# A change to a kernel

A Trainium2 kernel in raw Bass. Each change is traced through the code before it is run; then its result is given, and at the end why.

## The kernel

This version passes the check below. Lines that stand in the diff are not repeated here, as marked.

~~~python
from contextlib import ExitStack
# ... lines 2 to 7 stand in the diff
P = 128
HEADS = 16
# ... lines 10 to 16 stand in the diff
def build(nc, x, cond, consts, W_q, b_q, W_kv, b_kv, no_op_k, no_op_v, W_proj, b_proj,
          W_z, U_z, C_z, b_z, W_r, U_r, C_r, b_r, W, U, C_, b, out):
    B, T, D = x.shape
    KC = D // P
    G = B // GB
    SLICES = T // TS
    PAIRS = TS // 2
    HD = D // HEADS
    assert B == 64 and KC == 2 and HD * HALF == P and GB * HEADS == P and G == 8
    with ExitStack() as ctx:
        def sb(name, shape, dt=F32):
            return ctx.enter_context(nc.sbuf_tensor(name, shape, dt))
        def sem(name):
            return ctx.enter_context(nc.semaphore(name))
        ps = ctx.enter_context(nc.psum_tensor("ps", [P, 8, 512], F32))
        cst = sb("cst", [P, P + HALF + GB])
        ident = cst[:, 0:P]
        head_mask = cst[:, P:P + HALF]
        batch_mask = cst[:, P + HALF:]
        bias_rows = sb("bias_rows", [BIAS_ROWS, P])
        cond_sb = sb("cond_sb", [B, D])
        wq = sb("wq", [P, KC, D])
        wkv = sb("wkv", [P, KC, 2 * D])
# ... lines 40 to 45 stand in the diff
        condT = sb("condT", [P, KC, B])
        wqT = sb("wqT", [P, 2, D])
        kv_off = sb("kv_off", [P, 4])
        dkv = sb("dkv", [P, 4, B])
        blk = sb("blk", [P, 4, B, HALF])
        dq = sb("dq", [P, KC, G, 2, GB * HALF])
        s_off = sb("s_off", [P, G])
        nproj = sb("nproj", [P, G, D])
        x_off = sb("x_off", [P, KC])
# ... lines 55 to 60 stand in the diff
        r_g = sb("r_g", [P, KC, B])
# ... lines 62 to 71 stand in the diff
        gru_in = sem("gru_in")
        out_done = sem("out_done")
        pe_prep = sem("pe_prep")
        act_prep = sem("act_prep")
        dve_prep = sem("dve_prep")
        turn_ready = sem("turn_ready")
        xT_act = sem("xT_act")
        xT_dve = sem("xT_dve")
        score_ready = sem("score_ready")
        w1_ready = sem("w1_ready")
        w1m_ready = sem("w1m_ready")
        attn_ready = sem("attn_ready")
        x1_ready = sem("x1_ready")
        clean = sem("clean")
        v_ready = sem("v_ready")
        seeded = [sem("seeded_z"), sem("seeded_r"), sem("seeded_c")]
        h_ready = sem("h_ready")
        r_pre = sem("r_pre")
        z_pre = sem("z_pre")
        c_pre = sem("c_pre")
# ... lines 92 to 98 stand in the diff
        yT_ready = sem("yT_ready")
# ... lines 100 to 109 stand in the diff
            sp.dma_start(cst[:], consts).then_inc(small_in, 16)
            sp.dma_start(cond_sb[:], cond).then_inc(small_in, 16)
            for src, at, n in ((b_q, BQ, 2), (no_op_k, NK, 2), (no_op_v, NV, 2), (b_kv, BKV, 4),
                               (b_proj, BP, 2), (b_z, BZ, 2), (b_r, BR, 2), (b, BC, 2)):
                sp.dma_start(bias_rows[at:at + n, :], src).then_inc(small_in, 16)
            for s in range(SLICES):
                if s >= 2:
                    sp.wait_ge(turn_ready, 4 * (s - 1))
                for q in range(2):
                    src = x[:, s * TS:(s + 1) * TS, :].rearrange("b (i q) d -> q b i d", q=2)[q]
# ... lines 120 to 132 stand in the diff
            mm = nc.tensor.matmul
            pe.wait_ge(small_in, 16 * 10)
            for k in range(KC):
                nc.tensor.transpose(ps[:, 0, k * B:(k + 1) * B], cond_sb[:, k * P:(k + 1) * P], ident[0:B, 0:B])
            nc.tensor.transpose(ps[:, 0, 256:256 + BIAS_ROWS], bias_rows[:],
                                ident[0:BIAS_ROWS, 0:BIAS_ROWS]).then_inc(pe_prep, 1)
            pe.wait_ge(attn_in, 16 * 3)
            for j in range(2):
                for k in range(KC):
                    i = nc.tensor.transpose(ps[:, 1, j * D + k * P:j * D + (k + 1) * P],
                                            wq[:, k, j * P:(j + 1) * P], ident)
            i.then_inc(pe_prep, 1)
            pe.wait_ge(dve_prep, 1)
            for o in range(4):
                for k in range(KC):
                    i = mm(ps[:, 2, o * B:(o + 1) * B], wkv[:, k, o * P:(o + 1) * P], condT[:, k, :],
                           start=(k == 0), stop=(k == KC - 1))
            i.then_inc(pe_prep, 1)
            pe.wait_ge(dve_prep, 2)
            for m in range(KC):
                for j in range(2):
                    mm(ps[:, 3, m:m + 1], wp[:, j, m * P:(m + 1) * P], bias[:, NV + j:NV + j + 1],
                       start=(j == 0), stop=(j == 1))
            pe.wait_ge(dve_prep, 5)
            for g in range(G):
                for j in range(2):
                    i = mm(ps[j * 64:(j + 1) * 64, 3, 8 + g:9 + g], blk[:, j, g * GB:(g + 1) * GB, :],
                           bias[:, BQ + j:BQ + j + 1], start=True, stop=True)
            i.then_inc(pe_prep, 1)
            pe.wait_ge(act_prep, 1)
            for k in range(KC):
                for j in range(2):
                    mm(ps[:, 4 + 2 * k + j, :], wqT[:, j, k * P:(k + 1) * P], blk[:, j],
                       start=True, stop=True).then_inc(pe_prep, 1)
            pe.wait_ge(dve_prep, 6)
            for g in range(G):
                if g == 2:
                    pe.wait_ge(act_prep, 1)
                if g == 4:
                    pe.wait_ge(dve_prep, 7)
                for j in range(2):
                    i = mm(ps[j * 64:(j + 1) * 64, g // 2, (g % 2) * D:(g % 2 + 1) * D],
# ... lines 175 to 204 stand in the diff
                            i = mm(bank[:, :, gl * GB:(gl + 1) * GB],
# ... lines 206 to 216 stand in the diff
                for m in range(KC):
                    for k in range(KC):
                        i = mm(ps[:, 7, (g * KC + m) * B:(g * KC + m + 1) * B],
                               w_cond[g][:, k, m * P:(m + 1) * P], condT[:, k, :],
                               start=(k == 0), stop=(k == KC - 1))
            i.then_inc(pe_prep, 1)
            for bank in range(6):
                i = mm(ps[:, bank, :], zeros[:, 0:P], zeros[:], start=True, stop=True)
# ... lines 225 to 288 stand in the diff
                act.dma_start(dst[:], src.rearrange("(k p) n -> p k n", p=P)).then_inc(attn_in, 16)
            for src, dst in ((W_r, w_in[R]), (W_z, w_in[Z]), (W, w_in[C]), (U_r, w_rec[R]),
                             (U_z, w_rec[Z]), (U, w_rec[C])):
                act.dma_start(dst[:], src.rearrange("(k p) n -> p k n", p=P)).then_inc(gru_in, 16)
            act.wait_ge(pe_prep, 2)
            nc.scalar.copy(wqT[:].rearrange("p j c -> p (j c)"), ps[:, 1, :]).then_inc(act_prep, 1)
            act.wait_ge(pe_prep, 6)
            nc.scalar.copy(dq[:, 0, :, 0, :], ps[:, 4].rearrange("p (g n) -> p g n", g=G))
            nc.scalar.copy(dq[:, 0, :, 1, :], ps[:, 5].rearrange("p (g n) -> p g n", g=G)).then_inc(act_prep, 1)
            for n in range(2):
# ... lines 299 to 358 stand in the diff
            def per_column(v, n):
                return v.rearrange("p (c u) -> p c u", u=1).broadcast_to([P, v.shape[1], n])
            nc.vector.memset(zeros[:], 0.0)
            dve.wait_ge(pe_prep, 1)
            nc.vector.tensor_copy(condT[:].rearrange("p k b -> p (k b)"),
                                  ps[:, 0, 0:KC * B]).then_inc(dve_prep, 1)
            nc.vector.tensor_copy(bias[:], ps[:, 0, 256:256 + BIAS_ROWS]).then_inc(dve_prep, 1)
            dve.wait_ge(dve_prep, 2)
            nc.vector.tensor_tensor(kv_off[:], bias[:, BKV:BKV + 4], bias[:, NK:NK + 4],
                                    ALU.subtract).then_inc(dve_prep, 1)
            dve.wait_ge(dve_prep, 3)
            dve.wait_ge(pe_prep, 3)
            nc.vector.tensor_tensor(dkv[:], ps[:, 2, 0:4 * B].rearrange("p (o b) -> p o b", o=4),
                                    per_column(kv_off[:], B), ALU.add).then_inc(dve_prep, 1)
            dve.wait_ge(dve_prep, 4)
            for first in (0, 2):
                for o in (first, first + 1):
                    i = nc.vector.tensor_tensor(
                        blk[:, o], per_column(dkv[:, o], HALF),
                        head_mask.rearrange("p (u h) -> p u h", u=1).broadcast_to([P, B, HALF]), ALU.mult)
                i.then_inc(dve_prep, 1)
            dve.wait_ge(pe_prep, 4)
            nc.vector.tensor_copy(s_off[:], ps[:, 3, 8:8 + G])
            nc.vector.tensor_tensor(x_off[:], ps[:, 3, 0:KC], bias[:, BP:BP + KC],
                                    ALU.add).then_inc(dve_prep, 1)
            dve.wait_ge(pe_prep, 8)
            for j in range(2):
                i = nc.vector.tensor_copy(dq[:, 1, :, j, :], ps[:, 6 + j].rearrange("p (g n) -> p g n", g=G))
            i.then_inc(dve_prep, 1)
            for n in range(2):
                dve.wait_ge(pe_prep, 11 + n)
# ... lines 390 to 458 stand in the diff
        "L1_cond_W_r", "L1_cond_U_r", "L1_cond_C_r", "L1_cond_b_r",
        "L1_cond_W", "L1_cond_U", "L1_cond_C", "L1_cond_b"]
_ROWS = {"b_q", "b_kv", "no_op_k", "no_op_v", "b_proj", "b_z", "b_r", "b"}
def kernel(**inputs):
    import numpy as np
    import concourse.bacc as bacc
    from concourse.bass_utils import run_bass_kernel_spmd
    nc = bacc.Bacc("TRN2", target_bir_lowering=False, num_devices=1)
    arrays, args = {}, []
    def give(name, a):
        a = np.ascontiguousarray(a)
        arrays[name] = a
        return nc.dram_tensor(name, a.shape, mybir.dt.from_np(a.dtype), kind="ExternalInput").ap()
    p = np.arange(P)
    consts = np.concatenate([np.eye(P), p[:, None] // 16 == np.arange(HALF),
                             p[:, None] // HALF % GB == np.arange(GB)], axis=1).astype(np.float32)
    for name in _INS:
        a = np.asarray(inputs[name])
        if name.split("cond_", 1)[-1] in _ROWS:
            a = a.reshape(-1, P)
        args.append(give("in_" + name, a))
        if name == "cond_1024":
            args.append(give("in_consts", consts))
    shape = np.asarray(inputs["x"]).shape
    args.append(nc.dram_tensor("out_0", shape, F32, kind="ExternalOutput").ap())
    build(nc, *args)
    r = run_bass_kernel_spmd(nc, [arrays], core_ids=[0])
    return r.results[0]["out_0"]
~~~

## The check

Each version is built for the chip and then run in the instruction-level simulator with its race detector on. The run must end, and the outputs must be finite and agree with the reference within bounds. A version can fail by a data race, a semaphore race, a deadlock, NaN or inf, wrong values, a read of memory that it has not written, or a refusal by the build. The simulator fills memory that was never written with NaN and refuses most reads of bytes that still belong to an earlier tile.

## Change 1, to the kernel above

~~~diff
--- before.py
+++ after.py
@@ -2,6 +2,7 @@
 import concourse.bass as bass
 from concourse import mybir
 F32 = mybir.dt.float32
+F32R = mybir.dt.float32r
 BF16 = mybir.dt.bfloat16
 ALU = mybir.AluOpType
 ACT = mybir.ActivationFunctionType
@@ -10,7 +11,7 @@
 HALF = 8
 GB = 8
 TS = 16
-UNROLL = 4
+GS = 4
 BQ, NK, NV, BKV, BP, BZ, BR, BC = 0, 2, 4, 6, 10, 12, 14, 16
 BIAS_ROWS = 18
 Z, R, C = 0, 1, 2
@@ -40,6 +41,9 @@
         wp = sb("wp", [P, KC, D])
         w_in = [sb(f"w_in{g}", [P, KC, D]) for g in range(3)]
         w_rec = [sb(f"w_rec{g}", [P, KC, D]) for g in range(3)]
+        w_hi = [sb(f"w_hi{g}", [P, KC, D], F32R) for g in range(3)]
+        w_lo = [sb(f"w_lo{g}", [P, KC, D], F32R) for g in range(3)]
+        u_part = [[sb(f"u{g}_{n}", [P, KC, D], BF16) for n in range(3)] for g in range(3)]
         w_cond = [sb(f"w_cond{g}", [P, KC, D]) for g in range(3)]
         xn = sb("xn", [P, 2, PAIRS, D])
         bias = sb("bias", [P, BIAS_ROWS])
@@ -55,6 +59,8 @@
         vcond = sb("vcond", [P, 3, KC, B])
         zeros = sb("zeros", [P, 512], BF16)
         xT = sb("xT", [P, KC, T, B])
+        x_hi = sb("x_hi", [P, KC, T, B], F32R)
+        x_lo = sb("x_lo", [P, KC, T, B], F32R)
         w1 = sb("w1", [P, G, TS * GB])
         w1m = sb("w1m", [P, G, TS * GB])
         h = sb("h", [P, 2, KC, B])
@@ -62,10 +68,13 @@
         z_g = sb("z_g", [P, KC, B])
         c_g = sb("c_g", [P, KC, B])
         rh = sb("rh", [P, KC, B])
+        h_rest = sb("h_rest", [P, KC, B])
+        h_last = sb("h_last", [P, KC, B], BF16)
+        rh_rest = sb("rh_rest", [P, KC, B])
+        rh_last = sb("rh_last", [P, KC, B], BF16)
         keep = sb("keep", [P, KC, B])
         zc = sb("zc", [P, KC, B])
         y = sb("y", [P, 2, KC, 2, B])
-        o_sb = sb("o_sb", [P, T // 2, D])
         small_in = sem("small_in")
         attn_in = sem("attn_in")
         x_in = [sem(f"x_in{s}") for s in range(SLICES)]
@@ -92,7 +101,15 @@
         r_ready = sem("r_ready")
         z_ready = sem("z_ready")
         c_ready = sem("c_ready")
+        h_rest_ready = sem("h_rest_ready")
+        h_last_ready = sem("h_last_ready")
         rh_ready = sem("rh_ready")
+        rh_rest_ready = sem("rh_rest_ready")
+        rh_last_ready = sem("rh_last_ready")
+        x_hi_ready = sem("x_hi_ready")
+        x_lo_ready = sem("x_lo_ready")
+        split = sem("split")
+        w_split = sem("w_split")
         keep_ready = sem("keep_ready")
         zc_ready = sem("zc_ready")
         y_ready = sem("y_ready")
@@ -100,10 +117,24 @@
         o_ready = sem("o_ready")
         GATE_BANK = {R: 0, Z: 2, C: 4}
         YT_BANK = 6
-        def gate(g, m, u):
-            return ps[:, GATE_BANK[g] + m, u * B:(u + 1) * B]
-        def gate_both(g, u):
-            return ps[:, GATE_BANK[g]:GATE_BANK[g] + KC, u * B:(u + 1) * B]
+        GROUPS = T // GS
+        assert GROUPS % 2 == 0 and GROUPS >= 4
+        def gate(g, m, par, v, n=1):
+            at = (par * GS + v) * B
+            return ps[:, GATE_BANK[g] + m, at:at + n * B]
+        def gate_both(g, par, v, n=1):
+            at = (par * GS + v) * B
+            return ps[:, GATE_BANK[g]:GATE_BANK[g] + KC, at:at + n * B]
+        def top(ap):
+            return ap.bitcast(BF16)[:, 1::2]
+        def pair_of(p):
+            return xT[:, :, bass.ds(2 * p, 2), :].rearrange("p k t b -> p k (t b)")
+        def groups(eng, body):
+            body(0, 0, first=True)
+            with eng.Fori(0, GROUPS // 2 - 1) as i:
+                body(2 * i + 1, 1)
+                body(2 * i + 2, 0)
+            body(GROUPS - 1, 1, last=True)
         block = ctx.enter_context(nc.Block())
         @block.sync
         def _(sp):
@@ -120,13 +151,12 @@
                     sp.dma_start(xn[q * B:(q + 1) * B, s % 2], src).then_inc(x_in[s], 16)
             for src, dst in ((C_r, w_cond[R]), (C_z, w_cond[Z]), (C_, w_cond[C])):
                 sp.dma_start(dst[:], src.rearrange("(k p) n -> p k n", p=P)).then_inc(gru_in, 16)
-            def store(pair):
+            with sp.Fori(0, T // 2) as pair:
                 sp.wait_ge(o_ready, pair + 1)
                 for q in range(2):
-                    dst = out.rearrange("b (i q) d -> q b i d", q=2)[q][:, bass.ds(pair, 1), :]
-                    sp.dma_start(dst, o_sb[q * B:(q + 1) * B, bass.ds(pair, 1), :]).then_inc(out_done, 16)
-            with sp.Fori(0, T // 2) as pair:
-                store(pair)
+                    dst = out.rearrange("b (i q) (k e) -> q b i k e", q=2, k=KC)[q][:, bass.ds(pair, 1)]
+                    src = pair_of(pair)[q * B:(q + 1) * B]
+                    sp.dma_start(dst.rearrange("b i k e -> b (i k) e"), src).then_inc(out_done, 16)
             sp.wait_ge(out_done, 16 * T)
         @block.tensor
         def _(pe):
@@ -175,30 +205,41 @@
                            blk[:, 2 + j, g * GB:(g + 1) * GB, :], wp[:, j, :], start=True, stop=True)
                 if g % 2:
                     i.then_inc(pe_prep, 1)
-            def attention(s, slot):
+            def turn(s):
+                pe.wait_ge(x_in[s], 32)
                 for q in range(4):
-                    (pe.wait_ge(xT_act, 2 * s + q // 2) if q % 2 == 0 else pe.wait_ge(xT_dve, 2 * s + q // 2))
+                    if q == 0 and s == 0:
+                        pe.wait_ge(act_prep, 4)
+                        pe.wait_ge(dve_prep, 10)
+                    elif q % 2 == 0:
+                        pe.wait_ge(xT_act, 2 * s + q // 2)
+                    elif 2 * s + q // 2:
+                        pe.wait_ge(xT_dve, 2 * s + q // 2)
                     for k in range(KC):
                         for p in range(2):
                             i = nc.tensor.transpose(
                                 ps[:, q % 2, k * 256 + p * P:k * 256 + (p + 1) * P],
-                                xn[:, slot, 2 * q + p, k * P:(k + 1) * P], ident)
+                                xn[:, s % 2, 2 * q + p, k * P:(k + 1) * P], ident)
                     i.then_inc(turn_ready, 1)
+            turn(0)
+            for s in range(SLICES):
                 pe.wait_ge(xT_act, 2 * s + 2)
                 pe.wait_ge(xT_dve, 2 * s + 2)
+                if s:
+                    pe.wait_ge(w1_ready, G * s)
                 for g in range(G):
-                    if g == 0:
-                        pe.wait_ge(w1_ready, G * s)
                     for k in range(KC):
                         i = mm(ps[:, 2 + g // 4, (g % 4) * P:(g % 4 + 1) * P], dq[:, k, g],
-                               xT[:, k, bass.ds(s * TS, TS), g * GB:(g + 1) * GB],
+                               xT[:, k, s * TS:(s + 1) * TS, g * GB:(g + 1) * GB],
                                start=(k == 0), stop=(k == KC - 1))
                     if g % 4 == 3:
                         i.then_inc(score_ready, 1)
+                if s < SLICES - 1:
+                    turn(s + 1)
                 for gh in range(2):
                     pe.wait_ge(w1m_ready, 2 * s + gh + 1)
                     for m in range(KC):
-                        if gh == 0 and m == 0:
+                        if gh == 0 and m == 0 and s:
                             pe.wait_ge(x1_ready, 4 * s)
                         bank = ps[:, 4 + gh * 2 + m].rearrange("p (t c) -> p t c", c=4 * GB)
                         for gl in range(4):
@@ -206,11 +247,6 @@
                                    nproj[:, gh * 4 + gl, m * P:(m + 1) * P], w1m[:, gh * 4 + gl],
                                    start=True, stop=True)
                         i.then_inc(attn_ready, 1)
-            pe.wait_ge(act_prep, 4)
-            pe.wait_ge(dve_prep, 10)
-            for s in range(SLICES):
-                pe.wait_ge(x_in[s], 32)
-                attention(s, s % 2)
             pe.wait_ge(gru_in, 16 * 9)
             pe.wait_ge(x1_ready, 4 * SLICES)
             for g in range(3):
@@ -225,64 +261,71 @@
             i.then_inc(clean, 1)
             def add(dst, lhsT, rhs):
                 return mm(dst, lhsT, rhs, start=False, stop=False, skip_group_check=True)
-            def project(g, t, u):
+            def project(g, m, k, grp, par):
+                for w, xp in ((w_hi, x_hi), (w_lo, x_hi), (w_hi, x_lo)):
+                    add(gate(g, m, par, 0, GS), w[g][:, k, m * P:(m + 1) * P],
+                        xp[:, k, bass.ds(grp * GS, GS), :].rearrange("p t b -> p (t b)"))
+            def recur(g, par, v, whole, rest, last, waits, done):
+                for n, (part, used) in enumerate(((whole, 3), (rest, 2), (last, 1))):
+                    for k in range(KC):
+                        if waits:
+                            pe.wait_ge(waits[n], waits[3] + k + 1)
+                        moving = part[:, k] if n == 2 else top(part[:, k])
+                        for w in range(used):
+                            for m in range(KC):
+                                i = add(gate(g, m, par, v), u_part[g][w][:, k, m * P:(m + 1) * P], moving)
+                                if n == 2 and k == KC - 1 and done and (done[1] or m == KC - 1):
+                                    i.then_inc(done[0], 1)
+            PLAN = [[(R, 0, 0), (R, 0, 1), (R, 1, 0)],
+                    [(R, 1, 1), (Z, 0, 0), (Z, 0, 1)],
+                    [(Z, 1, 0), (C, 0, 0), (C, 0, 1)],
+                    [(Z, 1, 1), (C, 1, 0), (C, 1, 1)]]
+            def group(grp, par, first=False, last=False):
+                for v in range(GS):
+                    t = GS * grp + v
+                    h_prev = h[:, (v + 1) % 2]
+                    recur(R, par, v, h_prev, h_rest, h_last,
+                          (h_ready, h_rest_ready, h_last_ready, 2 * t), (r_pre, True))
+                    recur(Z, par, v, h_prev, h_rest, h_last, None, (z_pre, False))
+                    if not (first and v < 2):
+                        slot = (v // 2 + 1) % 2
+                        pair = 2 * grp + v // 2 - 1
+                        if v % 2 == 0:
+                            pe.wait_ge(y_ready, 2 * pair + 2)
+                            if not first:
+                                pe.wait_ge(o_ready, pair)
+                        i = nc.tensor.transpose(ps[:, YT_BANK, (v % 2) * P:(v % 2 + 1) * P],
+                                                y[:, slot, v % 2].rearrange("p t b -> p (t b)"), ident)
+                        if v % 2:
+                            i.then_inc(yT_ready, 1)
+                    recur(C, par, v, rh, rh_rest, rh_last,
+                          (rh_ready, rh_rest_ready, rh_last_ready, 2 * t), (c_pre, True))
+                    if not last:
+                        for g, m, k in PLAN[v]:
+                            if (g, m, k) in ((R, 0, 0), (Z, 0, 0), (C, 0, 0)):
+                                pe.wait_ge(seeded[g], grp + 2)
+                            if (g, m, k) == (Z, 0, 0):
+                                pe.wait_ge(z_ready, t + 1)
+                            elif (g, m, k) == (Z, 1, 0) or (g, m, k) == (Z, 1, 1):
+                                pe.wait_ge(z_ready, t + 1)
+                            elif g == C and (k == 0 or v == 3):
+                                pe.wait_ge(c_ready, 2 * t + m + 1)
+                            project(g, m, k, grp + 1, 1 - par)
+            pe.wait_ge(x_lo_ready, 4 * SLICES)
+            pe.wait_ge(w_split, 3)
+            for g in (R, Z, C):
+                pe.wait_ge(seeded[g], 1)
                 for m in range(KC):
                     for k in range(KC):
-                        add(gate(g, m, u), w_in[g][:, k, m * P:(m + 1) * P], xT[:, k, bass.ds(t, 1), :])
-            def turn_pair(pair, slot):
-                pe.wait_ge(y_ready, 2 * pair + 2)
-                pe.wait_ge(o_ready, pair)
-                for k in range(KC):
-                    i = nc.tensor.transpose(ps[:, YT_BANK, k * P:(k + 1) * P], y[:, slot, k], ident)
-                i.then_inc(yT_ready, 1)
-            def step(t, u, pair_slot, pair, left):
-                nxt = (u + 1) % UNROLL
-                hs = (u + 1) % 2
-                for k in range(KC):
-                    pe.wait_ge(h_ready, 2 * t + k + 1)
-                    for m in range(KC):
-                        i = add(gate(R, m, u), w_rec[R][:, k, m * P:(m + 1) * P], h[:, hs, k])
-                        if k == KC - 1:
-                            i.then_inc(r_pre, 1)
-                for k in range(KC):
-                    for m in range(KC):
-                        i = add(gate(Z, m, u), w_rec[Z][:, k, m * P:(m + 1) * P], h[:, hs, k])
-                i.then_inc(z_pre, 1)
-                if left > 0:
-                    pe.wait_ge(seeded[C], t + 2)
-                    project(C, t + 1, nxt)
-                for k in range(KC):
-                    pe.wait_ge(rh_ready, 2 * t + k + 1)
-                    for m in range(KC):
-                        i = add(gate(C, m, u), w_rec[C][:, k, m * P:(m + 1) * P], rh[:, k])
-                        if k == KC - 1:
-                            i.then_inc(c_pre, 1)
-                if left > 0:
-                    pe.wait_ge(seeded[R], t + 3 if left > 1 else t + 2)
-                    project(R, t + 1, nxt)
-                    pe.wait_ge(seeded[Z], t + 3 if left > 1 else t + 2)
-                    if left == 1:
-                        pe.wait_ge(z_ready, t + 1)
-                    project(Z, t + 1, nxt)
-                if pair is not None:
-                    turn_pair(pair, pair_slot)
-            pe.wait_ge(seeded[C], 2)
-            project(C, 0, 0)
-            pe.wait_ge(seeded[R], 2)
-            project(R, 0, 0)
-            pe.wait_ge(seeded[Z], 2)
-            project(Z, 0, 0)
-            step(0, 0, 0, None, T - 1)
-            LOOPS = (T - 1) // UNROLL
-            with pe.Fori(0, LOOPS) as i4:
-                for n in range(UNROLL):
-                    even = (n + 1) % 2 == 0
-                    step(UNROLL * i4 + n + 1, (n + 1) % UNROLL, (n // 2) % 2,
-                         2 * i4 + n // 2 if even else None, 99)
-            for t in range(LOOPS * UNROLL + 1, T):
-                pair = t // 2 - 1
-                step(t, t % UNROLL, pair % 2, pair if t % 2 == 0 else None, T - 1 - t)
-            turn_pair(T // 2 - 1, (T // 2 - 1) % 2)
+                        project(g, m, k, 0, 0)
+            pe.wait_ge(w_split, 6)
+            groups(pe, group)
+            pe.wait_ge(y_ready, T)
+            pe.wait_ge(o_ready, T // 2 - 1)
+            for k in range(KC):
+                i = nc.tensor.transpose(ps[:, YT_BANK, k * P:(k + 1) * P],
+                                        y[:, 1, k].rearrange("p t b -> p (t b)"), ident)
+            i.then_inc(yT_ready, 1)
         @block.scalar
         def _(act):
             for src, dst in ((W_kv, wkv), (W_q, wq), (W_proj, wp)):
@@ -299,60 +342,70 @@
                 act.wait_ge(pe_prep, 9 + n)
                 nc.scalar.copy(nproj[:, 2 * n:2 * n + 2, :].rearrange("p g e -> p (g e)"),
                                ps[:, n, :]).then_inc(act_prep, 1)
-            def attention(s):
-                for q in (0, 2):
+            def turned(s, which=(0, 2)):
+                for q in which:
                     act.wait_ge(turn_ready, 4 * s + q + 1)
                     nc.scalar.copy(
                         xT[:, :, bass.ds(s * TS + 4 * q, 4), :].rearrange("p k t b -> p k (t b)"),
                         ps[:, 0].rearrange("p (k n) -> p k n", k=KC)).then_inc(xT_act, 1)
-                for g in range(G):
-                    act.wait_ge(score_ready, 2 * s + g // 4 + 1)
+            def softmax(s, gh):
+                for g in range(4 * gh, 4 * gh + 4):
                     if g % 4 == 0:
-                        act.wait_ge(w1m_ready, 2 * s)
+                        act.wait_ge(score_ready, 2 * s + g // 4 + 1)
                     nc.scalar.activation(w1[:, g], ps[:, 2 + g // 4, (g % 4) * P:(g % 4 + 1) * P],
                                          ACT.Sigmoid, bias=s_off[:, g:g + 1]).then_inc(w1_ready, 1)
+            def round_x1(s):
+                for gh in range(2):
+                    for m in range(KC):
+                        act.wait_ge(x1_ready, 4 * s + 2 * gh + m + 1)
+                        cols = slice(4 * GB * gh, 4 * GB * (gh + 1))
+                        nc.scalar.copy(x_hi[:, m, bass.ds(s * TS, TS), cols],
+                                       xT[:, m, bass.ds(s * TS, TS), cols]).then_inc(x_hi_ready, 1)
             act.wait_ge(dve_prep, 7)
-            with act.Fori(0, SLICES) as s:
-                attention(s)
-            def seed(g, u, n=1):
-                for k in range(n):
-                    i = nc.scalar.copy(gate_both(g, u + k), vcond[:, g])
-                i.then_inc(seeded[g], n)
+            turned(0)
+            with act.Fori(0, SLICES - 1) as s:
+                softmax(s, 0)
+                turned(s + 1, (0,))
+                softmax(s, 1)
+                turned(s + 1, (2,))
+                round_x1(s)
+            softmax(SLICES - 1, 0)
+            softmax(SLICES - 1, 1)
+            round_x1(SLICES - 1)
+            def seed(g, par):
+                for m in range(KC):
+                    i = nc.scalar.copy(
+                        gate(g, m, par, 0, GS).rearrange("p (t b) -> p t b", t=GS),
+                        vcond[:, g, m].rearrange("p (u b) -> p u b", u=1).broadcast_to([P, GS, B]))
+                i.then_inc(seeded[g], 1)
             act.wait_ge(v_ready, 1)
             act.wait_ge(clean, 1)
-            for g in (C, R, Z):
-                seed(g, 0, 2)
-            def step(t, u, left):
-                ahead = (u + 2) % UNROLL
-                for m in range(KC):
-                    act.wait_ge(r_pre, 2 * t + m + 1)
-                    nc.scalar.activation(r_g[:, m], gate(R, m, u), ACT.Sigmoid).then_inc(r_ready, 1)
-                if left > 1:
-                    seed(R, ahead)
-                act.wait_ge(z_pre, t + 1)
-                nc.scalar.activation(z_g[:], gate_both(Z, u), ACT.Sigmoid).then_inc(z_ready, 1)
-                if left > 1:
-                    seed(Z, ahead)
-                for m in range(KC):
-                    act.wait_ge(c_pre, 2 * t + m + 1)
-                    nc.scalar.activation(c_g[:, m], gate(C, m, u), ACT.Tanh).then_inc(c_ready, 1)
-                if left > 1:
-                    seed(C, ahead)
+            for g in (R, Z, C):
+                seed(g, 0)
             def copy_pair(pair):
                 act.wait_ge(yT_ready, pair + 1)
-                nc.scalar.copy(o_sb[:, bass.ds(pair, 1), :].rearrange("p i e -> p (i e)"),
-                               ps[:, YT_BANK, 0:D]).then_inc(o_ready, 1)
-            step(0, 0, T - 1)
-            LOOPS = (T - 1) // UNROLL
-            with act.Fori(0, LOOPS) as i4:
-                for n in range(UNROLL):
-                    step(UNROLL * i4 + n + 1, (n + 1) % UNROLL, 99)
-                    if n % 2:
-                        copy_pair(2 * i4 + n // 2)
-            for t in range(LOOPS * UNROLL + 1, T):
-                step(t, t % UNROLL, T - 1 - t)
-                if t % 2 == 0:
-                    copy_pair(t // 2 - 1)
+                nc.scalar.copy(pair_of(pair), ps[:, YT_BANK, 0:D].rearrange("p (k e) -> p k e", k=KC)
+                               ).then_inc(o_ready, 1)
+            def group(grp, par, first=False, last=False):
+                for v in range(GS):
+                    t = GS * grp + v
+                    for m in range(KC):
+                        act.wait_ge(r_pre, 2 * t + m + 1)
+                        nc.scalar.activation(r_g[:, m], gate(R, m, par, v), ACT.Sigmoid).then_inc(r_ready, 1)
+                    if v == 0 and not last:
+                        seed(R, 1 - par)
+                    act.wait_ge(z_pre, t + 1)
+                    nc.scalar.activation(z_g[:], gate_both(Z, par, v), ACT.Sigmoid).then_inc(z_ready, 1)
+                    if v == 0 and not last:
+                        seed(Z, 1 - par)
+                    for m in range(KC):
+                        act.wait_ge(c_pre, 2 * t + m + 1)
+                        nc.scalar.activation(c_g[:, m], gate(C, m, par, v), ACT.Tanh).then_inc(c_ready, 1)
+                    if v == 1 and not last:
+                        seed(C, 1 - par)
+                    if v % 2 and not (first and v < 2):
+                        copy_pair(2 * grp + v // 2 - 1)
+            groups(act, group)
             copy_pair(T // 2 - 1)
         @block.vector
         def _(dve):
@@ -390,69 +443,113 @@
                 nc.vector.tensor_copy(nproj[:, 4 + 2 * n:6 + 2 * n, :].rearrange("p g e -> p (g e)"),
                                       ps[:, 2 + n, :]).then_inc(dve_prep, 1)
             dve.wait_ge(dve_prep, 10)
-            with dve.Fori(0, SLICES) as s:
-                for q in (1, 3):
-                    dve.wait_ge(turn_ready, 4 * s + q + 1)
-                    nc.vector.tensor_copy(
-                        xT[:, :, bass.ds(s * TS + 4 * q, 4), :].rearrange("p k t b -> p k (t b)"),
-                        ps[:, 1].rearrange("p (k n) -> p k n", k=KC)).then_inc(xT_dve, 1)
-                for gh in range(2):
-                    dve.wait_ge(w1_ready, G * s + 4 * gh + 4)
-                    if gh == 0:
-                        dve.wait_ge(attn_ready, 4 * s)
-                    nc.vector.tensor_tensor(
-                        w1m[:, 4 * gh:4 * gh + 4].rearrange("p g (t b) -> p (g t) b", b=GB),
-                        w1[:, 4 * gh:4 * gh + 4].rearrange("p g (t b) -> p (g t) b", b=GB),
-                        batch_mask.rearrange("p (u b) -> p u b", u=1).broadcast_to([P, 4 * TS, GB]),
-                        ALU.mult).then_inc(w1m_ready, 1)
+            def turned(s, q):
+                dve.wait_ge(turn_ready, 4 * s + q + 1)
+                nc.vector.tensor_copy(
+                    xT[:, :, bass.ds(s * TS + 4 * q, 4), :].rearrange("p k t b -> p k (t b)"),
+                    ps[:, 1].rearrange("p (k n) -> p k n", k=KC)).then_inc(xT_dve, 1)
+            def mask(s, gh):
+                dve.wait_ge(w1_ready, G * s + 4 * gh + 4)
+                nc.vector.tensor_tensor(
+                    w1m[:, 4 * gh:4 * gh + 4].rearrange("p g (t b) -> p (g t) b", b=GB),
+                    w1[:, 4 * gh:4 * gh + 4].rearrange("p g (t b) -> p (g t) b", b=GB),
+                    batch_mask.rearrange("p (u b) -> p u b", u=1).broadcast_to([P, 4 * TS, GB]),
+                    ALU.mult).then_inc(w1m_ready, 1)
+            def block_of(s, gh, m):
+                return slice(None), m, bass.ds(s * TS, TS), slice(4 * GB * gh, 4 * GB * (gh + 1))
+            def residual(s):
                 for gh in range(2):
                     for m in range(KC):
                         dve.wait_ge(attn_ready, 4 * s + 2 * gh + m + 1)
-                        x_cols = xT[:, m, bass.ds(s * TS, TS), 4 * GB * gh:4 * GB * (gh + 1)]
+                        cols = xT[block_of(s, gh, m)]
                         nc.vector.scalar_tensor_tensor(
-                            out=x_cols, in0=ps[:, 4 + 2 * gh + m].rearrange("p (t c) -> p t c", t=TS),
-                            scalar=x_off[:, m:m + 1], in1=x_cols,
+                            out=cols, in0=ps[:, 4 + 2 * gh + m].rearrange("p (t c) -> p t c", t=TS),
+                            scalar=x_off[:, m:m + 1], in1=cols,
                             op0=ALU.add, op1=ALU.add).then_inc(x1_ready, 1)
+                for gh in range(2):
+                    for m in range(KC):
+                        dve.wait_ge(x_hi_ready, 4 * s + 2 * gh + m + 1)
+                        at = block_of(s, gh, m)
+                        nc.vector.tensor_tensor(x_lo[at], xT[at], x_hi[at].bitcast(F32),
+                                                ALU.subtract).then_inc(x_lo_ready, 1)
+            for q in (1, 3):
+                turned(0, q)
+            with dve.Fori(0, SLICES - 1) as s:
+                for gh in range(2):
+                    turned(s + 1, 2 * gh + 1)
+                    mask(s, gh)
+                residual(s)
+            for gh in range(2):
+                mask(SLICES - 1, gh)
+            residual(SLICES - 1)
             dve.wait_ge(pe_prep, 13)
             nc.vector.tensor_tensor(
                 vcond[:].rearrange("p g k b -> p (g k) b"),
                 ps[:, 7, 0:6 * B].rearrange("p (o b) -> p o b", o=6),
                 per_column(bias[:, BZ:BZ + 6], B), ALU.add).then_inc(v_ready, 1)
             nc.vector.memset(h[:, 1], 0.0).then_inc(h_ready, 2)
-            def step(t, u):
-                now, last = u % 2, (u + 1) % 2
+            nc.vector.memset(h_rest[:], 0.0).then_inc(h_rest_ready, 2)
+            nc.vector.memset(h_last[:], 0.0).then_inc(h_last_ready, 2)
+            def parts(whole, ready, rest, rest_ready, last, last_ready, n):
                 for k in range(KC):
-                    dve.wait_ge(r_ready, 2 * t + k + 1)
-                    nc.vector.tensor_tensor(rh[:, k], r_g[:, k], h[:, last, k], ALU.mult).then_inc(rh_ready, 1)
-                dve.wait_ge(z_ready, t + 1)
-                nc.vector.scalar_tensor_tensor(out=keep[:], in0=z_g[:], scalar=1.0, in1=h[:, last],
-                                               op0=ALU.subtract, op1=ALU.mult).then_inc(keep_ready, 1)
-                dve.wait_ge(y_ready, t)
-                dve.wait_ge(keep_ready, t + 1)
+                    dve.wait_ge(ready, n + k + 1)
+                    nc.vector.tensor_tensor(rest[:, k], whole[:, k], top(whole[:, k]),
+                                            ALU.subtract).then_inc(rest_ready, 1)
                 for k in range(KC):
-                    dve.wait_ge(c_ready, 2 * t + k + 1)
-                    nc.vector.tensor_tensor(zc[:, k], z_g[:, k], c_g[:, k], ALU.mult).then_inc(zc_ready, 1)
-                    dve.wait_ge(zc_ready, 2 * t + k + 1)
-                    nc.vector.tensor_tensor(h[:, now, k], zc[:, k], keep[:, k],
-                                            ALU.subtract).then_inc(h_ready, 1)
-            step(0, 0)
-            LOOPS = (T - 1) // UNROLL
-            with dve.Fori(0, LOOPS) as i4:
-                for n in range(UNROLL):
-                    step(UNROLL * i4 + n + 1, (n + 1) % UNROLL)
-            for t in range(LOOPS * UNROLL + 1, T):
-                step(t, t % UNROLL)
+                    dve.wait_ge(rest_ready, n + k + 1)
+                    nc.vector.tensor_tensor(last[:, k], rest[:, k], top(rest[:, k]),
+                                            ALU.subtract).then_inc(last_ready, 1)
+            def group(grp, par, first=False, last=False):
+                for v in range(GS):
+                    t = GS * grp + v
+                    now, prev = h[:, v % 2], h[:, (v + 1) % 2]
+                    for k in range(KC):
+                        dve.wait_ge(r_ready, 2 * t + k + 1)
+                        nc.vector.tensor_tensor(rh[:, k], r_g[:, k], prev[:, k], ALU.mult).then_inc(rh_ready, 1)
+                    parts(rh, rh_ready, rh_rest, rh_rest_ready, rh_last, rh_last_ready, 2 * t)
+                    dve.wait_ge(z_ready, t + 1)
+                    nc.vector.scalar_tensor_tensor(out=keep[:], in0=z_g[:], scalar=1.0, in1=prev,
+                                                   op0=ALU.subtract, op1=ALU.mult).then_inc(keep_ready, 1)
+                    for k in range(KC):
+                        dve.wait_ge(c_ready, 2 * t + k + 1)
+                        nc.vector.tensor_tensor(zc[:, k], z_g[:, k], c_g[:, k], ALU.mult).then_inc(zc_ready, 1)
+                    dve.wait_ge(keep_ready, t + 1)
+                    if not (first and v < 2):
+                        dve.wait_ge(y_ready, t - 1)
+                    for k in range(KC):
+                        dve.wait_ge(zc_ready, 2 * t + k + 1)
+                        nc.vector.tensor_tensor(now[:, k], zc[:, k], keep[:, k],
+                                                ALU.subtract).then_inc(h_ready, 1)
+                    if not (last and v == GS - 1):
+                        parts(now, h_ready, h_rest, h_rest_ready, h_last, h_last_ready, 2 * t + 2)
+            groups(dve, group)
         @block.gpsimd
         def _(pool):
-            pool.wait_ge(x1_ready, 4 * SLICES)
-            def residual(t, pair, par, slot):
-                pool.wait_ge(h_ready, 2 * t + 4)
-                pool.wait_ge(yT_ready, pair)
-                nc.gpsimd.tensor_tensor(y[:, slot, :, par], xT[:, :, bass.ds(t, 1), :].rearrange("p k t b -> p k (t b)"),
-                                        h[:, par], ALU.add).then_inc(y_ready, 1)
-            with pool.Fori(0, T // 4) as i4:
-                for n in range(4):
-                    residual(4 * i4 + n, 2 * i4 + n // 2, n % 2, n // 2)
+            tt, copy = nc.gpsimd.tensor_tensor, nc.gpsimd.tensor_copy
+            done = [0]
+            def after(i):
+                i.then_inc(split, 1)
+                done[0] += 1
+                pool.wait_ge(split, done[0])
+            pool.wait_ge(gru_in, 16 * 9)
+            for g in (R, Z, C):
+                after(copy(w_hi[g][:], w_in[g][:]))
+                tt(w_lo[g][:], w_in[g][:], w_hi[g][:].bitcast(F32), ALU.subtract).then_inc(w_split, 1)
+            for g in (R, Z, C):
+                for n in range(2):
+                    after(copy(u_part[g][n][:], w_rec[g][:]))
+                    after(tt(w_rec[g][:], w_rec[g][:], u_part[g][n][:], ALU.subtract))
+                copy(u_part[g][2][:], w_rec[g][:]).then_inc(w_split, 1)
+            def group(grp, par, first=False, last=False):
+                for v in range(GS):
+                    t = GS * grp + v
+                    slot = v // 2
+                    pool.wait_ge(h_ready, 2 * t + 4)
+                    if v % 2 == 0 and not (first):
+                        pool.wait_ge(yT_ready, 2 * grp + slot - 1)
+                    tt(y[:, slot, :, v % 2], xT[:, :, bass.ds(t, 1), :].rearrange("p k t b -> p k (t b)"),
+                       h[:, v % 2], ALU.add).then_inc(y_ready, 1)
+            groups(pool, group)
 _INS = ["x", "cond_1024", "L0_cond_W_q", "L0_cond_b_q", "L0_cond_W_kv", "L0_cond_b_kv",
         "L0_cond_no_op_k", "L0_cond_no_op_v", "L0_cond_W_proj", "L0_cond_b_proj",
         "L1_cond_W_z", "L1_cond_U_z", "L1_cond_C_z", "L1_cond_b_z",
~~~

### Trace

1. The diff, in order.
- Constants: `F32R` added, `UNROLL` replaced by `GS = 4`.
- Buffers: `w_hi`, `w_lo`, `u_part`, `x_hi`, `x_lo`, `h_rest`, `h_last`, `rh_rest`, `rh_last` added; `o_sb` removed.
- Semaphores: `h_rest_ready`, `h_last_ready`, the `rh_` pair, `x_hi_ready`, `x_lo_ready`, `split`, `w_split`.
- `gate` now puts two parities of four steps in each bank: R in banks 0-1, Z in 2-3, C in 4-5.
- SP stores from `xT`.
- PE: `turn(s + 1)` moves ahead of attention; `project` runs four steps at once; `recur` uses bf16 parts; `PLAN` spreads projections.
- ACT: rounding to `x_hi`, group seeding, output copy into `xT`.
- DVE: `x_lo`, `parts`, reordered masks and residuals.
- Pool: weight splits, y sums.

2. Space. T is not printed. At T = 64, `xT`, `x_hi`, `x_lo` take 3 x 32768 = 98304 bytes. The GRU weights and parts take 5 x 6144 + 9216 = 39936, the attention weights 8192, `xn` 16384, `blk`, `dq`, `nproj` 24576, `w1`, `w1m` 8192. The remaining tensors come to 16064, `y`, `h`, `vcond` and the small gate tiles among them. The sum is 211648. The Trainium skill's SBUF page leaves about 208 KiB, so about 1,200 bytes remain. It fits narrowly at T = 64, and only the reclaimed `o_sb` makes that possible.

3. Operand legality. F32R operands are produced as F32R: `w_hi` by a Pool copy, `w_lo` by a Pool subtract, `x_hi` by ACT, `x_lo` by DVE. Each projection streams 4 x 64 = 256 columns, inside one bank. `top` views 64 fp32 as 128 bf16 and takes the odd halves, the high words. Pool touches only SBUF. The destination rearrange `"b i k e -> b (i k) e"` merges an i of size 1 with k; the single i leaves only k's step, so the pattern is expressible.

4. Precision. Does the bf16 split lose bits? `top(h)` truncates, `rest` is exact, and `h_last` carries the remaining low bits. The weights have three bf16 parts, used 3, 2 and 1 times. The dropped products are near fp32 rounding. The hi/lo projection drops only lo x lo. Closed.

5. Attention pipeline, s = 0. `turn(0)` waits `act_prep` 4 and `dve_prep` 10, so banks 0-3 are free of preparation reads. Parts 2 and 3 wait `xT_act` 1 and `xT_dve` 1. Scores then fill banks 2-3. `turn(1)` part 0 needs `xT_act` 2, held; part 2 needs 3, given by `turned(s + 1, (0,))` after `softmax(0, 0)`, which needs only `score_ready` 1. Part 3 needs `xT_dve` 3 from DVE's `turned(1, 1)`. No cycle appears. At s = SLICES - 1 no turn follows, and ACT and DVE have matching tails.

6. ACT lost `act.wait_ge(w1m_ready, 2 * s)`; can it overwrite `w1` before the mask reads it? `round_x1(s - 1)` waits `x1_ready` 4s, and DVE issues those residuals after both masks; they also need attention that waits `w1m_ready`. Likewise DVE lost `attn_ready` 4s before the mask, but `residual(s - 1)` already waited up to 4s. Both are covered. The residual's in-place `xT` write follows `attn_ready`, which PE issues after the scores.

7. Weight split. Pool waits `gru_in` 144, then `after` waits each copy before its dependent subtract. `w_lo` brings `w_split` to 3, the third parts to 6; PE waits 3 before projecting and 6 before recurring. Who else reads the altered `w_rec`? `recur` uses only `u_part`.

8. Shared banks. The skill's PSUM page makes two engines in one bank and quadrant an error even at disjoint columns, so each phase needs checking. At group 0, v = 0, ACT reads R, seeds R parity 1, making `seeded[R]` 2, reads Z, seeds Z, and reads C. PLAN[0] waits `seeded[R]` grp + 2 = 2, after both R reads. At v = 1, (R,1,1) follows the C recurrence, whose `rh_ready` 2t + 2 stands on both R activations. (Z,0,0) waits `z_ready` t + 1. At v = 2, (Z,1,0) waits the same and (C,0,0) waits `c_ready` 2t + 1 for bank 4. At v = 3, (C,1,0) waits 2t + 2 for bank 5.

9. Could the ACT seed of Z at v = 0 meet PE's Z recurrence at v = 1? PE first waits `h_ready`, reached through `c_ready`, whose activations follow the seed; the skill calls ACT a strict FIFO. The C seed at v = 1 precedes the R activation of v = 2, hence `rh_ready` and the next C recurrence. Within a step, `r_pre` and `c_pre` rise per m, and PE moves to the other bank. `z_pre` rises after the last m. Closed.

10. Accumulation. The `clean` matmuls cover banks 0-5 with start, so every column bit is set; the seeds replace data and later matmuls add. Bank 6 transposes clear only bank 6. A middle trip, grp = 7, par 1, uses columns 256-511 and seeds columns 0-255 for grp 8, whose old values were read in grp 6.

11. Parts and reuse. `memset` gives each of the three h counts 2. After step t, `parts` starts at 2t + 2, waits `h_ready` 2t + 3 and 2t + 4, and raises the rest counts to 2t + 4; PE at t + 1 waits 2t + 4. DVE overwrites `h_rest` after `c_ready` of step t, so PE's R and Z reads are past. `rh_rest` waits through the preceding C likewise. `parts` is skipped only at the last step.

12. Output path. At grp = 1, v = 0, pair = 1, slot 1: PE waits `y_ready` 4 and `o_ready` 1. Pool writes slot 0 for pair 2 after `yT_ready` 2 * 1 - 1 = 1, pair 0's transpose. DVE waits `y_ready` t - 1 before replacing h(t - 2). `copy_pair` overwrites `xT` columns 2p and 2p + 1 only after both y sums have read them. Earlier rounding reads finished before `x_lo_ready`. SP waits `o_ready` pair + 1. At the end PE waits `y_ready` T and `o_ready` T/2 - 1, and the last copy follows.

13. Forecast: no printed line breaks an order. The riskiest new access is the projection into a bank ACT also reads, closed by the `seeded`, `z_ready` and `c_ready` waits in `PLAN`. The residual doubts are the narrow space total and builder acceptance of the new views. A pass is the likelier result.

Verdict before the run: it passes the check (chance of passing: 79 in 100).

### Result

The version passed the check.

## Why change 1 passed

A near version deadlocked:

~~~text
DeadlockException: Deadlock detected!
simulate(): machine quiescent with 52 timeline(s) still parked — deadlock:
  core 0 I-232: parked on SemWait { wait: SyncWait { sync_type: semaphore, id: 113, ant_name: Some("xT_dve"), wait_mode: sem_ge_imm, wait_value: Some(3), wait_reg: None }, receive_overhead_ns: 29 }
  core 0 I-3357: parked on SemWait { wait: SyncWait { sync_type: semaphore, id: 106, ant_name: Some("gru_in"), wait_mode: sem_ge_imm, wait_value: Some(144), wait_reg: None }, receive_overhead_ns: 35 }
[cut]
~~~

From that version to this one (the hunks that bear on the fault; 2 others are left out):

~~~diff
--- before.py
+++ after.py
@@ -441,31 +444,43 @@
                                       ps[:, 2 + n, :]).then_inc(dve_prep, 1)
             dve.wait_ge(dve_prep, 10)
-            with dve.Fori(0, SLICES) as s:
-                for q in (1, 3):
-                    dve.wait_ge(turn_ready, 4 * s + q + 1)
-                    nc.vector.tensor_copy(
-                        xT[:, :, bass.ds(s * TS + 4 * q, 4), :].rearrange("p k t b -> p k (t b)"),
-                        ps[:, 1].rearrange("p (k n) -> p k n", k=KC)).then_inc(xT_dve, 1)
-                for gh in range(2):
-                    dve.wait_ge(w1_ready, G * s + 4 * gh + 4)
-                    nc.vector.tensor_tensor(
-                        w1m[:, 4 * gh:4 * gh + 4].rearrange("p g (t b) -> p (g t) b", b=GB),
-                        w1[:, 4 * gh:4 * gh + 4].rearrange("p g (t b) -> p (g t) b", b=GB),
-                        batch_mask.rearrange("p (u b) -> p u b", u=1).broadcast_to([P, 4 * TS, GB]),
-                        ALU.mult).then_inc(w1m_ready, 1)
+            def turned(s, q):
+                dve.wait_ge(turn_ready, 4 * s + q + 1)
+                nc.vector.tensor_copy(
+                    xT[:, :, bass.ds(s * TS + 4 * q, 4), :].rearrange("p k t b -> p k (t b)"),
+                    ps[:, 1].rearrange("p (k n) -> p k n", k=KC)).then_inc(xT_dve, 1)
+            def mask(s, gh):
+                dve.wait_ge(w1_ready, G * s + 4 * gh + 4)
+                nc.vector.tensor_tensor(
+                    w1m[:, 4 * gh:4 * gh + 4].rearrange("p g (t b) -> p (g t) b", b=GB),
+                    w1[:, 4 * gh:4 * gh + 4].rearrange("p g (t b) -> p (g t) b", b=GB),
+                    batch_mask.rearrange("p (u b) -> p u b", u=1).broadcast_to([P, 4 * TS, GB]),
+                    ALU.mult).then_inc(w1m_ready, 1)
+            def block_of(s, gh, m):
+                return slice(None), m, bass.ds(s * TS, TS), slice(4 * GB * gh, 4 * GB * (gh + 1))
+            def residual(s):
                 for gh in range(2):
                     for m in range(KC):
                         dve.wait_ge(attn_ready, 4 * s + 2 * gh + m + 1)
-                        x_cols = xT[:, m, bass.ds(s * TS, TS), 4 * GB * gh:4 * GB * (gh + 1)]
+                        cols = xT[block_of(s, gh, m)]
                         nc.vector.scalar_tensor_tensor(
-                            out=x_cols, in0=ps[:, 4 + 2 * gh + m].rearrange("p (t c) -> p t c", t=TS),
-                            scalar=x_off[:, m:m + 1], in1=x_cols,
+                            out=cols, in0=ps[:, 4 + 2 * gh + m].rearrange("p (t c) -> p t c", t=TS),
+                            scalar=x_off[:, m:m + 1], in1=cols,
                             op0=ALU.add, op1=ALU.add).then_inc(x1_ready, 1)
                 for gh in range(2):
                     for m in range(KC):
                         dve.wait_ge(x_hi_ready, 4 * s + 2 * gh + m + 1)
-                        at = (slice(None), m, bass.ds(s * TS, TS), slice(4 * GB * gh, 4 * GB * (gh + 1)))
+                        at = block_of(s, gh, m)
                         nc.vector.tensor_tensor(x_lo[at], xT[at], x_hi[at].bitcast(F32),
                                                 ALU.subtract).then_inc(x_lo_ready, 1)
+            for q in (1, 3):
+                turned(0, q)
+            with dve.Fori(0, SLICES - 1) as s:
+                for gh in range(2):
+                    turned(s + 1, 2 * gh + 1)
+                    mask(s, gh)
+                residual(s)
+            for gh in range(2):
+                mask(SLICES - 1, gh)
+            residual(SLICES - 1)
             dve.wait_ge(pe_prep, 13)
             nc.vector.tensor_tensor(
~~~

The riskiest place is the order among `turn(s + 1)`, the masks and attention. PE now runs `turn(s + 1)` before the matmuls that raise `attn_ready`. For s = 0, part 3 of `turn(1)` waits `xT_dve` 2 * 1 + 1 = 3. In this version DVE runs `turned(s + 1, 2 * gh + 1)` before `mask(s, gh)` and before `residual(s)`, so the third increment needs only `turn_ready` 6, which PE gives in part 1. The copy for part 3 stands behind `mask(0, 0)`, which waits only `w1_ready` 4, and then waits `turn_ready` 8, which PE gives once `xT_act` 3 and `xT_dve` 3 have come.

The near version's DVE did both copies of a slice at the head of its own trip. `xT_dve` stood at 2 after trip 0's copies; the third came in trip 1, after residuals that wait `attn_ready`, which PE raises only after `turn(1)`. Each waited on the other. The message shows I-232 parked on `xT_dve` 3, likely PE in part 3 of `turn(1)`; the `gru_in` 144 wait is likely Pool, downstream, with SP held at `turn_ready` before the last loads. The near version's ACT lines are not printed, but a stop in part 3 suggests that part 2's `xT_act` 3 had already come, so splitting ACT's softmax is probably not what broke this cycle (not run). The rule, each engine working through its queue in order, comes from the code and the message.

On a chip. No chip run of this version is shown, and a pass in the simulator leaves that open.

The trace in hindsight. The forecast was right. Step 5 decided it: "Part 3 needs `xT_dve` 3 from DVE's `turned(1, 1)`" is the very count on which the near version stopped. It was brief: it left out part 1's wait, `xT_dve` 2, and did not quote that DVE issues that copy before `mask(0, 0)` and the residuals. Recounted: 211648 bytes at T = 64, leaving about 1,200; `seeded[R]` 2 at group 0; `y_ready` 4 and `o_ready` 1 at group 1. Step 2 rested on a guessed T, and step 4 on the unprinted precision of F32R; the run settles that the kernel fits, that the new views build and that the precision suffices for the check.

To carry over. When one engine's work for the next slice is moved ahead of its current slice's results, check that every engine feeding the moved waits issues its next-slice copies before it waits on those results.
